# A change to a kernel

A Trainium2 kernel in raw Bass. Each change is traced through the code before it is run; then its result is given, and at the end why.

## The inputs

From the reference program:

~~~python
kernel_name = 'mk_flamingo_gated_d2_seqx_r8_8a2b3d'
~~~

The reference program's inputs, by name, type and shape:

~~~text
x: float32 [16, 64, 256]
ctx_1024: float32 [16, 64, 128]
mask_BxS2_bf1: bool [16, 64]
g_xattn: float32 [2]
g_ffn: float32 [2]
L0_xattn_Wq: float32 [256, 256]
L0_xattn_bq: float32 [256]
L0_xattn_Wk: float32 [128, 256]
L0_xattn_bk: float32 [256]
L0_xattn_Wv: float32 [128, 256]
L0_xattn_bv: float32 [256]
L0_xattn_Wkv_dca: float32 [128, 512]
L0_xattn_bkv_dca: float32 [512]
L0_xattn_qn_w: float32 [16]
L0_xattn_qn_b: float32 [16]
L0_xattn_kn_w: float32 [16]
L0_xattn_kn_b: float32 [16]
L0_xattn_kn_dca_w: float32 [16]
L0_xattn_kn_dca_b: float32 [16]
L0_xattn_Wo: float32 [256, 256]
L0_xattn_bo: float32 [256]
L0_ffn_gate_w: float32 [16, 256]
L0_ffn_Wg: float32 [16, 256, 64]
L0_ffn_Wu: float32 [16, 256, 64]
L0_ffn_Wd: float32 [16, 64, 256]
L0_ffn_sWg: float32 [256, 64]
L0_ffn_sWu: float32 [256, 64]
L0_ffn_sWd: float32 [64, 256]
L0_ffn_shared_gate_w: float32 [256, 1]
L1_xattn_Wq: float32 [256, 2048]
L1_xattn_Wk: float32 [128, 1024]
L1_xattn_Wv: float32 [128, 1024]
L1_xattn_Wo: float32 [2048, 256]
L1_ffn_lut: float32 [16]
L1_ffn_gate_idx: int32 [688, 256]
L1_ffn_up_idx: int32 [688, 256]
L1_ffn_down_idx: int32 [256, 688]
~~~

## The kernel

This version passes the check below. Parts that the changes do not touch are left out, as marked.

~~~python
from contextlib import ExitStack
import numpy as np
import concourse.bass as bass
from concourse import mybir
ALU = mybir.AluOpType
ACT = mybir.ActivationFunctionType
F32 = mybir.dt.float32
F32R = mybir.dt.float32r
BF16 = mybir.dt.bfloat16
I32 = mybir.dt.int32
U32 = mybir.dt.uint32
U8 = mybir.dt.uint8
AX = mybir.AxisListType.X
P = 128
B, S, D = 16, 64, 256
DV = 128
GROUPS = 4
TG = B * S // GROUPS
BG = TG // S
TILES = TG // P
# ... lines 21 to 33 left out
INTER, LUT = 688, 16
FC = -(-INTER // P)
FLAST = INTER - (FC - 1) * P
IG = INTER // GROUPS
DG = D // GROUPS
ROUNDS = (DC * IG, DC * IG, FC * DG)
# ... lines 40 to 58 left out
    def up(self):
        self.n += 1
        return self.sem, 1
    def at(self, g, n):
        return self.sem, g * self.per_group + (n + self.base)
    def last(self, g):
        return self.sem, self.n + self.base
def build(nc, a):
    ctx = ExitStack()
    with ctx:
# ... lines 69 to 72 left out
        def signals(phase, **per_group):
            return {k: Signal(sem(f"{phase}_{k}"), n) for k, n in per_group.items()}
        ps = ctx.enter_context(nc.psum_tensor("ps", [P, 8, 512], F32))[:]
# ... lines 76 to 87 left out
        mask_rows = sb("mask_rows", [P, 2, TG], BF16)
# ... lines 89 to 96 left out
        xT_hi = sb("xT_hi", [P, DC, TG], F32R)
        xT_lo = sb("xT_lo", [P, DC, TG], F32R)
        shared_r = sb("shared_r", [P, 2 * NWA], F32R)
        wB_hi = sb("wB_hi", [P, GROUPS * GB], F32R)
        wB_lo = sb("wB_lo", [P, GROUPS * GB], F32R)
# ... lines 102 to 104 left out
        with nc.sbuf_tensor("workA", [P, 11714], F32) as early, \
                nc.sbuf_tensor("workAr", [P, 4 * TG + 2 * DC * TG + TILES * 32 + 2 * P + NVEC + NVK], F32R) as early_r:
# ... lines 107 to 112 left out
        workr = sb("workr", [P, 8 * TG + NSEL], F32R)
# ... lines 114 to 146 left out
        def wF(w):
            n = DC * FC * P
            return (w[:, 0:n].rearrange("p (c n) -> p c n", c=DC), w[:, n:2 * n].rearrange("p (c n) -> p c n", c=DC),
                    w[:, 2 * n:2 * n + FC * D].rearrange("p (c n) -> p c n", c=FC))
        fg_hi, fu_hi, fd_hi = wF(wB_hi)
        fg_lo, fu_lo, fd_lo = wF(wB_lo)
# ... lines 153 to 172 left out
        Bp = signals("B", dve=12, logits_done=1, shifted=1, exp_ready=1, gate_ready=1, comb_ready=2,
                     combT_done=1, combT_hi=1, combT_lo=1, gu_done=CH, tanh_ready=CH, h1=CH, h2=CH, bc_done=CH,
                     h3=CH, h_hi=CH, h_lo=CH, out_done=1, x_done=TILES, join_done=4, join_hi=4, join_lo=4)
        B_prep_in = sem("B_prep_in")
        C = signals("C", mask_ready=2, ctx_masked=TILES, cx_hi=1, cx_lo=1, q_done=2 * PAIRS1, q_ready=2 * PAIRS1,
                    scores_done=4, maxed=4, shifted=4, exp_ready=4, summed=4, recip_ready=4, probs_ready=4,
                    pT_done=4, pT_hi=4, pT_lo=4, z_done=2 * BG, z_hi=2 * BG, z_lo=2 * BG, out_done=2, x_done=2,
                    bits=4 * 3, level1=8 * 3, chosen=3 * 3, dec_hi=3, dec_lo=3)
        C_nat_in, C_idx_in = sem("C_nat_in"), sem("C_idx_in")
        Dp = signals("D", gu_done=FC, tanh_ready=FC, h1=FC, h3=FC, h_hi=FC, h_lo=FC, out_done=1,
                     x_done=TILES)
        free_at_start = [s.start_at(n) for s, n in ((A["x_done"], 1), (Bp["x_done"], 1), (C["x_done"], 1),
                                                    (Dp["x_done"], 1), (Bp["join_lo"], 1), (Bp["h2"], 3), (Dp["h3"], 3))]
        def front_stats(dve, f, g):
# ... lines 187 to 193 left out
            nc.vector.tensor_scalar(ve, mv[:, :, 1], 1e-5, None, ALU.add).then_inc(*front["var_ready"].up())
        def front_norm(dve, f, g):
            dve.wait_ge(*front["rstd_ready"].at(f, 1))
            for t in range(TILES):
                nc.vector.tensor_scalar(xn[:, t, :], x[:, g * TILES + t, :], mv[:, t, 0:1], rstd[:, t:t + 1],
                                        ALU.subtract, ALU.mult).then_inc(*front["xn_ready"].up())
# ... lines 200 to 218 left out
        def turn(src, to):
            for c in range(DC):
                for t in range(TILES):
                    last = nc.tensor.transpose(ps[:, to, c * TG + t * P:c * TG + (t + 1) * P],
                                               src[:, t, c * P:(c + 1) * P], ident)
            return last
        def front_pe(pe, f, to):
            pe.wait_ge(*front["xn_ready"].at(f, TILES))
            turn(xn, to).then_inc(*front["xT_done"].up())
        def front_upper(act, f, to, hi=xT_hi):
            act.wait_ge(*front["xT_done"].at(f, 1))
            nc.scalar.copy(split_tokens(hi), ps[:, to, :]).then_inc(*front["hi_ready"].up())
        def front_lower(dve, f, to, hi=xT_hi, lo=xT_lo):
            dve.wait_ge(*front["hi_ready"].at(f, 1))
            nc.vector.tensor_tensor(split_tokens(lo), ps[:, to, :], split_tokens(hi).bitcast(F32),
                                    ALU.subtract).then_inc(*front["lo_ready"].up())
# ... lines 235 to 239 left out
        def mm3(out, l_hi, l_lo, r_hi, r_lo, start, stop, loose=False):
            for i, (l, r) in enumerate(((l_hi, r_hi), (l_hi, r_lo), (l_lo, r_hi))):
                last = nc.tensor.matmul(out, l, r, start=start and i == 0, stop=stop and i == 2)
            return last
# ... lines 244 to 250 left out
        v2 = [take(TILES * 8 * 2 * 32).rearrange("p (t k h n) -> p t k h n", t=TILES, k=8, h=2) for _ in range(2)]
# ... lines 252 to 258 left out
        qx = take(2 * DC * TG).rearrange("p (k h n) -> p k h n", h=2, n=S)
        gsum, gssq, gvar, gln, guess, gsq, gfix, grs = (take(64) for _ in range(8))
        smA, rcA = (take(64).rearrange("p (t n) -> p t n", t=TILES) for _ in range(2))
        take_r = carver(workAr)
        ctxm = [take_r(TG).rearrange("p (b n) -> p b n", b=BG) for _ in range(4)]
        aT_hi, aT_lo = (take_r(DC * TG).rearrange("p (c n) -> p c n", c=DC) for _ in range(2))
        neg_maxA = take_r(TILES * 32).rearrange("p (t n) -> p t n", t=TILES)
        ident_A = take_r(P)
        bias_r, bias_sel = take_r(NVEC + NVK), take_r(P)
# ... lines 268 to 270 left out
        def ctx_rows(g, lo, hi):
            return ctx_T[:, bass.ds(g * TG, TG)].rearrange("p (b n) -> p b n", b=BG)[:, :, lo:hi]
        def kv_bank(t):
            return ps[:, KV + t, :]
        def pe_A_kv_main(pe, n, t):
# ... lines 276 to 279 left out
            mm3(kv_bank(t), m[0], m[1], wkv_hi, wkv_lo, True, False)
        def pe_A_kv_last(pe, t):
            m = [c.rearrange("p b n -> p (b n)")[:, t * P:(t + 1) * P] for c in ctxm]
            mm3(kv_bank(t), m[2], m[3], wkvd_hi, wkvd_lo, False, False)
# ... lines 284 to 302 left out
        def pe_A_turn(pe, n):
            for k, to in enumerate((QT, KT)):
# ... lines 305 to 307 left out
                for c in range(DC):
                    for t in range(TILES):
                        last = nc.tensor.transpose(ps[:, to, c * TG + t * P:c * TG + (t + 1) * P],
# ... lines 311 to 332 left out
        def act_A_ctx(act, n):
            for i, (lo, hi) in enumerate(PARTS):
                nc.scalar.copy(ctxm[2 * i][:, :, lo:hi], ctx_rows(n, lo, hi)).then_inc(*A["ctx_hi"].up())
# ... lines 336 to 338 left out
        def act_A_v(act, n):
            for h in range(2):
                nc.scalar.copy(v2[n % 2][:, :, :, h, h * HD0:(h + 1) * HD0],
# ... lines 342 to 358 left out
        def dve_A_ctx(dve, n):
            for i, (lo, hi) in enumerate(PARTS):
                dve.wait_ge(*A["ctx_hi"].at(n, i + 1))
                nc.vector.tensor_tensor(ctxm[2 * i + 1][:, :, lo:hi], ctx_rows(n, lo, hi),
                                        ctxm[2 * i][:, :, lo:hi].bitcast(F32), ALU.subtract
                                        ).then_inc(*A["ctx_lo"].up())
        def dve_A_var(dve, n, order):
            for i, k in enumerate(order):
                dve.wait_ge(*A["squared"].at(n, i + 1))
                nc.vector.tensor_reduce(gssq.rearrange("p (t k h) -> p t k h", t=TILES, k=2)[:, :, k, :],
                                        sq4[:, :, k, :].rearrange("p t (h n) -> p t h n", n=HD0), AX, ALU.add
                                        ).then_inc(*A["dve"].up())
            dve.wait_ge(*A["dve"].at(n, 2))
            nc.vector.tensor_scalar(gvar, gssq, 1.0 / HD0, 1e-6, ALU.mult, ALU.add).then_inc(*A["grp_var"].up())
        def dve_A_scale(dve, n):
# ... lines 374 to 379 left out
            nc.vector.scalar_tensor_tensor(out=grs, in0=gfix, scalar=1.5, in1=guess, op0=ALU.add,
# ... lines 381 to 390 left out
        def dve_A_k(dve, n):
            dve.wait_ge(*A["qT_done"].at(n, 2))
            for i, (lo, hi) in enumerate(PARTS):
                nc.vector.tensor_scalar(kT[:, :, lo:hi], ps[:, KT, :].rearrange("p (k n) -> p k n", n=S)[:, :, lo:hi],
                                        cols[:, 2 + 2 * i:3 + 2 * i], cols[:, 3 + 2 * i:4 + 2 * i],
                                        ALU.mult, ALU.add).then_inc(*A["kT_ready"].up())
# ... lines 397 to 425 left out
        def act_A_probs(act, g, t):
            act.wait_ge(*A["pT_done"].at(g, t + 1))
            nc.scalar.copy(split_tokens(pT[:, t]), split_tokens(ps[:, 2 * t:2 * t + 2, :])
# ... lines 429 to 438 left out
        def act_A_upper(act, g):
            act.wait_ge(*A["pv_done"].at(g, 1))
            nc.scalar.copy(by_batch(aT_hi), attended(g)).then_inc(*A["an_hi"].up())
        def act_A_prep(act, g):
            act.wait_ge(A_prep_in, g * 16 + 16)
            nc.scalar.copy(wB_hi[:, bass.ds(g * GB, GB)], stage[:, 0:GB]).then_inc(*A["prep_hi"].up())
# ... lines 445 to 450 left out
        def dve_A_sum(dve, g, t):
            dve.wait_ge(*A["exp_ready"].at(g, t + 1))
            for i, (lo, hi) in enumerate(PARTS):
                nc.vector.tensor_reduce(smA[:, t, 16 * i:16 * i + 16], probs[:, t, :, lo:hi], AX,
                                        ALU.add).then_inc(*A["summed"].up())
            dve.wait_ge(*A["summed"].at(g, 2 * t + 2))
            nc.vector.reciprocal(rcA[:, t, :], smA[:, t, :]).then_inc(*A["recip_ready"].up())
        def dve_A_lower(dve, g):
            dve.wait_ge(*A["an_hi"].at(g, 1))
            nc.vector.tensor_tensor(by_batch(aT_lo), attended(g), by_batch(aT_hi).bitcast(F32),
                                    ALU.subtract).then_inc(*A["an_lo"].up())
        def dve_A_add(dve, g):
            dve.wait_ge(*A["o_done"].at(g, 1))
            xg = x[:, g * TILES:(g + 1) * TILES, :]
            nc.vector.scalar_tensor_tensor(out=xg, in0=ps[:, out_bank(g), :].rearrange("p (t n) -> p t n", t=TILES),
                                           scalar=tg[:, 0:1], in1=xg, op0=ALU.mult,
                                           op1=ALU.add).then_inc(*A["x_done"].up())
# ... lines 468 to 473 left out
        def pool_A_prep(pool, g, half):
            pool.wait_ge(*A["prep_hi"].at(g, 1))
            r = slice(half * GB // 2, (half + 1) * GB // 2)
            nc.gpsimd.tensor_tensor(wB_lo[:, bass.ds(g * GB, GB)][:, r], stage[:, r],
                                    wB_hi[:, bass.ds(g * GB, GB)][:, r].bitcast(F32), ALU.subtract
                                    ).then_inc(*A["prep_lo"].up())
        def keep_warm(n, bank):
            for _ in range(n):
                nc.tensor.matmul(ps[:, bank, :], shared_r[:, 0:P], shared_r[:, 0:512], start=True, stop=True)
        def pe_A_start(pe):
            pe.wait_ge(wA_hi_ready, 1)
            keep_warm(5, 0)
            front_pe(pe, 0, FRONT_A)
# ... lines 487 to 499 left out
            front_pe(pe, 1, OUT_A)
# ... lines 501 to 504 left out
        def pe_A(pe, g, more):
# ... lines 506 to 513 left out
            if more:
# ... lines 515 to 520 left out
                front_pe(pe, g + 2, FRONT_A)
# ... lines 522 to 536 left out
        def act_A_start(act):
            for half in range(2):
                r = slice(half * S, half * S + S)
                nc.scalar.copy(bias_sel[r].rearrange("p (b n) -> p b n", b=2), bc_mid(ident[r, r], 2)
                               ).then_inc(ident_A_ready, 1)
            front_upper(act, 0, FRONT_A)
            nc.scalar.copy(ident_A, ident).then_inc(ident_A_ready, 1)
            act.wait_ge(centred, 6)
            nc.scalar.copy(bias_r[:, 0:3 * D], bias[:, 0:3 * D]).then_inc(bias_hi_ready, 1)
            act.wait_ge(wA2_in, 16)
            nc.scalar.copy(wA_hi[:, NWC + 2 * D:], stage[:, NWC + 2 * D:NWA]).then_inc(wA_hi_ready, 1)
            act.wait_ge(vec2_in, 16)
            nc.scalar.copy(bias_r[:, b_out], bias[:, b_out]).then_inc(bias_hi_ready, 1)
# ... lines 550 to 555 left out
            nc.scalar.copy(wS_hi, wS_in_raw).then_inc(setup_act, 1)
# ... lines 557 to 583 left out
        def dve_A_start(dve):
            def centre(v, first, n):
                h, mean = v.rearrange("p (h n) -> p h n", n=HD0), gsum[:, 0:n]
                nc.vector.tensor_reduce(mean, h, AX, ALU.add).then_inc(centred, 1)
# ... lines 588 to 590 left out
                nc.vector.tensor_tensor(h, h, bc_last(mean, HD0), ALU.subtract).then_inc(centred, 1)
# ... lines 592 to 600 left out
            nc.vector.tensor_tensor(wA_lo[:, 0:NWC], stage[:, 0:NWC], wA_hi[:, 0:NWC].bitcast(F32),
                                    ALU.subtract).then_inc(wA_lo_ready, 1)
            dve.wait_ge(wv_hi_ready, 1)
            r = slice(NWC, NWC + 2 * D)
            nc.vector.tensor_tensor(wA_lo[:, r], stage[:, r], wA_hi[:, r].bitcast(F32),
                                    ALU.subtract).then_inc(wv_lo_ready, 1)
# ... lines 607 to 612 left out
            nc.vector.tensor_tensor(bias_r[S:P, 0:3 * D], bias[S:P, 0:3 * D], bias_r[S:P, 0:3 * D].bitcast(F32),
                                    ALU.subtract).then_inc(bias_lo_ready, 1)
            dve.wait_ge(bias_hi_ready, 2)
            nc.vector.tensor_tensor(bias_r[S:P, b_out], bias[S:P, b_out], bias_r[S:P, b_out].bitcast(F32),
                                    ALU.subtract).then_inc(bias_lo_ready, 1)
# ... lines 618 to 624 left out
            nc.vector.tensor_tensor(lut_step, lp[:, :, 1], lp[:, :, 0], ALU.subtract).then_inc(setup_dve, 1)
# ... lines 626 to 628 left out
            nc.vector.tensor_tensor(wA_lo[:, r], stage[:, r], wA_hi[:, r].bitcast(F32),
                                    ALU.subtract).then_inc(wA_lo_ready, 1)
# ... lines 631 to 635 left out
        def dve_A(dve, g, more):
# ... lines 637 to 656 left out
            if n + 1 == GROUPS:
                dve.wait_ge(setup_act, 1)
                nc.vector.tensor_tensor(wS_lo, wS_in_raw, wS_hi.bitcast(F32), ALU.subtract).then_inc(setup_dve, 1)
# ... lines 660 to 690 left out
        m8, ixf = (take(TILES * 8).rearrange("p (t n) -> p t n", t=TILES) for _ in range(2))
        ix = take(TILES * 8).bitcast(U32).rearrange("p (t n) -> p t n", t=TILES)
        ex, chosen, wsel = (take(TILES * E).rearrange("p (t n) -> p t n", t=TILES) for _ in range(3))
        comb = take(TILES * (E + 1)).rearrange("p (t n) -> p t n", t=TILES)
        eq = take(TILES * E * TOPK).rearrange("p (t n k) -> p t n k", t=TILES, k=TOPK)
        wsum, wrec, whalf, sgate = (take(TILES) for _ in range(4))
        th, h1, h2, h3 = ([take(TG) for _ in range(3)] for _ in range(4))
        take_r = carver(workr)
        h_hi, h_lo = ([take_r(TG) for _ in range(3)] for _ in range(2))
        comb_rows = take_r(TG)
        combT_hi, combT_lo = comb_rows[0:E + 1], comb_rows[LOWER:LOWER + E + 1]
        sel = take_r((EC + 1) * P).rearrange("p (k n) -> p k n", k=EC + 1)
# ... lines 703 to 709 left out
        def gate_of(k):
            return ps[:, (3, 4, 1)[k % 3], 0:TG]
        def up_of(k):
            return ps[:, (3, 4, 1)[k % 3], TG:2 * TG]
        def spread_of(k):
            return ps[:, (5, 2)[k % 2], 0:TG]
        def gate_B(g, k):
            bank = (6, 5, 4, 1, 0, 3, 1, 4, 3)[k] if g == 0 else (3, 4, 1)[k % 3]
            return ps[:, bank, 0:TG]
        def up_B(g, k):
            bank = (6, 5, 4, 1, 0, 3, 1, 4, 3)[k] if g == 0 else (3, 4, 1)[k % 3]
            return ps[:, bank, TG:2 * TG] if k < EC else ps[F:2 * F, bank, 0:TG]
        def logits_B(g):
            return ps[:, 2 if g else 4, 0:TILES * NL]
        def combT_B(g):
            return ps[0:E + 1, 6, TG:2 * TG]
        def pe_B_logits(pe, g):
            x_split(pe, 4 + g)
            for t in range(TILES):
                for c in range(DC):
                    last = mm3(logits_B(g)[:, t * NL:(t + 1) * NL], xT_hi[:, c, t * P:(t + 1) * P],
                               xT_lo[:, c, t * P:(t + 1) * P], wr_hi[:, c, :], wr_lo[:, c, :], c == 0, c == DC - 1)
            last.then_inc(*Bp["logits_done"].up())
        def pe_B_gate_up(pe, g, k):
            pe.wait_ge(*Bp["h2"].at(g, k - 2))
            if k < EC:
                col = slice(k % 2 * P, k % 2 * P + P)
                for o, w_hi, w_lo in ((gate_B(g, k), eg_hi, eg_lo), (up_B(g, k), eu_hi, eu_lo)):
                    for c in range(DC):
                        last = mm3(o, w_hi[:, k // 2, c, col],
                                   w_lo[:, k // 2, c, col], xT_hi[:, c, :], xT_lo[:, c, :], c == 0, c == DC - 1)
            else:
                for c in range(DC):
                    last = mm3(gate_B(g, k), sgu_hi[:, c, :], sgu_lo[:, c, :], xT_hi[:, c, :],
# ... lines 744 to 759 left out
        def pe_B_down(pe, g, k):
            pe.wait_ge(*Bp["h_hi"].at(g, k + 1))
            pe.wait_ge(*Bp["h_lo"].at(g, k + 1))
            d_hi, d_lo = (ed_hi[:, k // 2, k % 2, :], ed_lo[:, k // 2, k % 2, :]) if k < EC else (sd_hi, sd_lo)
            for t in range(TILES):
                last = mm3(ps[:, 6 + t, 0:D], h_hi[k % 3][:, t * P:(t + 1) * P],
                           h_lo[k % 3][:, t * P:(t + 1) * P], d_hi, d_lo, k == 0, k == EC)
# ... lines 767 to 781 left out
        def pe_AB(pe):
# ... lines 783 to 825 left out
            front_pe(pe, 5, 0)
# ... lines 827 to 833 left out
        def pe_B(pe, g):
# ... lines 835 to 849 left out
            for k in range(5, EC + 1):
# ... lines 851 to 853 left out
                if k == EC:
                    pe.wait_ge(*Bp["join_lo"].at(g, 3))
                    front_pe(pe, 5 + g, 0)
# ... lines 857 to 873 left out
        def act_B_comb(act, g):
            act.wait_ge(*Bp["combT_done"].at(g, 1))
            nc.scalar.copy(combT_hi, combT_B(g)).then_inc(*Bp["combT_hi"].up())
        def act_B_upper(act, g, k):
            act.wait_ge(*Bp["h3"].at(g, k + 1))
            n = rows_B(k)
            nc.scalar.copy(h_hi[k % 3][0:n], h3[k % 3][0:n]).then_inc(*Bp["h_hi"].up())
        def act_B_join(act, g, r):
            act.wait_ge(*Bp["join_done"].at(g, r + 1))
            w = JOIN[r][0][:, bass.ds(g * HG + 2 * (r % 2), 2), :]
            nc.scalar.copy(w, ps[:, 0, :].rearrange("p (h n) -> p h n", h=2)).then_inc(*Bp["join_hi"].up())
# ... lines 885 to 927 left out
        def dve_B_gated(dve, g, k):
            n = rows_B(k)
            dve.wait_ge(*Bp["tanh_ready"].at(g, k + 1))
            nc.vector.scalar_tensor_tensor(out=h1[k % 3][0:n], in0=th[k % 3][0:n], scalar=1.0,
                                           in1=gate_B(g, k)[0:n], op0=ALU.add,
# ... lines 933 to 941 left out
        def dve_B_join(dve, g, r):
            dve.wait_ge(*Bp["join_hi"].at(g, r + 1))
            hi, lo = (w[:, bass.ds(g * HG + 2 * (r % 2), 2), :] for w in JOIN[r])
            nc.vector.tensor_tensor(lo, ps[:, 0, :].rearrange("p (h n) -> p h n", h=2),
                                    hi.bitcast(F32), ALU.subtract).then_inc(*Bp["join_lo"].up())
# ... lines 947 to 950 left out
        def dve_B_choice(dve, g):
# ... lines 952 to 956 left out
            nc.vector.tensor_tensor(ex, lgs[:, :, 0:E], m8[:, :, 0:1].broadcast_to([P, TILES, E]),
                                    ALU.subtract).then_inc(*Bp["shifted"].up())
# ... lines 959 to 967 left out
            nc.vector.tensor_reduce(chosen, eq, AX, ALU.add).then_inc(*Bp["dve"].up())
        def dve_B_weights(dve, g):
# ... lines 970 to 973 left out
            nc.vector.tensor_reduce(wsum, wsel, AX, ALU.add).then_inc(*Bp["dve"].up())
# ... lines 975 to 981 left out
            nc.vector.tensor_scalar(comb[:, :, E], sgate, 0.25, 0.25, ALU.mult, ALU.add).then_inc(*Bp["comb_ready"].up())
        def dve_B_comb(dve, g):
            dve.wait_ge(*Bp["combT_hi"].at(g, 1))
            nc.vector.tensor_tensor(combT_lo, combT_B(g), combT_hi.bitcast(F32),
                                    ALU.subtract).then_inc(*Bp["combT_lo"].up())
        def dve_B_add(dve, g):
            dve.wait_ge(*Bp["out_done"].at(g, 1))
            for t in range(TILES):
                xt = x[:, g * TILES + t, :]
                nc.vector.scalar_tensor_tensor(out=xt, in0=ps[:, 6 + t, 0:D], scalar=tg[:, 1:2], in1=xt,
                                               op0=ALU.mult, op1=ALU.add).then_inc(*Bp["x_done"].up())
# ... lines 993 to 1050 left out
        def pool_B(pool, g):
            front_pool(pool, 5 + g)
            for k in range(EC + 1):
                n = rows_B(k)
                pool.wait_ge(*Bp["h_hi"].at(g, k + 1))
                nc.gpsimd.tensor_tensor(h_lo[k % 3][0:n], h3[k % 3][0:n], h_hi[k % 3][0:n].bitcast(F32),
                                        ALU.subtract).then_inc(*Bp["h_lo"].up())
# ... lines 1058 to 1064 left out
        qt = take(PAIRS1 * 2 * TG).rearrange("p (j b h n) -> p j b h n", j=PAIRS1, b=BG, h=2)
        pC = take(2 * 512).rearrange("p (s k n) -> p s k n", s=2, k=8)
        smC, rcC = (take(4 * 8).rearrange("p (s n) -> p s n", s=4) for _ in range(2))
        bits = take(4 * RMAX).bitcast(I32).rearrange("p (b n) -> p b n", b=4)
        lev = take(8 * RMAX).rearrange("p (j n) -> p j n", j=8)
        take_r = carver(workr)
        pT_hi, pT_lo = (take_r(TILES * 512).rearrange("p (t n) -> p t n", t=TILES) for _ in range(2))
        cx_hi, cx_lo = (take_r(TILES * DV).rearrange("p (t n) -> p t n", t=TILES) for _ in range(2))
        ident_r = take_r(P)
        neg_max = take_r(4 * 8).rearrange("p (s n) -> p s n", s=4)
        z_hi, z_lo = (shared_r[:, i * HALF * TG:(i + 1) * HALF * TG].rearrange("p (h n) -> p h n", h=HALF)
# ... lines 1076 to 1083 left out
        ctx_g = stage[:, sum(ROUNDS):sum(ROUNDS) + TG]
# ... lines 1085 to 1088 left out
        def shape_r(v, r):
            return v.rearrange("p (c n) -> p c n", c=DC if r < 2 else FC)
        def pe_C_query(pe, g, n):
            if n >= 2:
                pe.wait_ge(*C["q_ready"].at(g, n - 1))
            for h in range(2):
                hh = 2 * n + h
                for c in range(DC):
                    last = mm3(q_of(n)[:, h * TG:(h + 1) * TG], wM_hi[:, hh, c * DV:(c + 1) * DV],
# ... lines 1098 to 1104 left out
        def pe_C(pe, g, more):
# ... lines 1106 to 1154 left out
            def output(u, t, heads):
# ... lines 1156 to 1159 left out
                for h in heads:
                    hh = u * HALF + h
                    last = mm3(ps[:, 2, t * D:(t + 1) * D], z_hi[:, h, t * P:(t + 1) * P],
# ... lines 1163 to 1188 left out
            front_pe(pe, 9 + g, 3)
# ... lines 1190 to 1196 left out
            else:
                for k in range(3):
                    pe_D_gate_up(pe, 0, k)
            output(1, 0, every)
            output(1, 1, every)
        def act_C_query(act, g, n):
            act.wait_ge(*C["q_done"].at(g, n + 1))
            nc.scalar.copy(qt[:, n % PAIRS1].rearrange("p b h n -> p h b n"),
                           q_of(n).rearrange("p (h b n) -> p h b n", h=2, b=BG)
                           ).then_inc(*C["q_ready"].up())
        def act_C_context(act, g):
            act.wait_ge(*C["ctx_masked"].at(g, TILES))
            nc.scalar.copy(split_tokens(cx_hi), split_tokens(ctx_n)).then_inc(*C["cx_hi"].up())
# ... lines 1210 to 1213 left out
        def act_C(act, g, more):
# ... lines 1215 to 1220 left out
            def upper_probs(u):
                for s in range(2):
                    act.wait_ge(*C["pT_done"].at(g, 2 * u + s + 1))
                    dst = pT_hi.rearrange("p t (j n) -> p t j n", j=PAIRS1)[:, :, 2 * s:2 * s + 2, :]
                    nc.scalar.copy(dst.rearrange("p t j n -> p j t n"),
                                   ps[:, TURNED[u][s], :].rearrange("p (j t n) -> p j t n", j=2, t=2)
                                   ).then_inc(*C["pT_hi"].up())
            def upper_z(u, k):
# ... lines 1229 to 1231 left out
                nc.scalar.copy(z_hi[:, :, k * S:(k + 1) * S],
# ... lines 1233 to 1239 left out
            def upper_decoded(r):
                act.wait_ge(*C["chosen"].at(g, 3 * r + 3))
                nc.scalar.copy(decoded((fg_hi, fu_hi, fd_hi), g, r), shape_r(lev[:, 0, 0:ROUNDS[r]], r)
# ... lines 1243 to 1253 left out
            upper_z(0, 0)
            upper_z(0, 1)
            upper_z(0, 2)
            upper_z(0, 3)
            upper_decoded(0)
            exps(1, 0)
            level1(1, (5, 6))
            exps(1, 1)
            level1(1, (7,))
            upper_probs(1)
            front_upper(act, 9 + g, 3)
            if more:
                upper_z(1, 0)
                upper_z(1, 1)
                upper_z(1, 2)
                upper_z(1, 3)
                upper_decoded(1)
                act.wait_ge(*C["scores_done"].at(g, 3))
                act_C_query(act, g + 1, 0)
                level1(2, (5,))
                act_C_query(act, g + 1, 1)
                act.wait_ge(*C["scores_done"].at(g, 4))
                level1(2, (6,))
                act_C_query(act, g + 1, 2)
                level1(2, (7,))
                act_C_query(act, g + 1, 3)
                act_C_context(act, g + 1)
                upper_decoded(2)
            else:
                for k in range(BG):
                    upper_z(1, k)
                upper_decoded(1)
                act_D_tanh(act, 0, 0)
                act_D_tanh(act, 0, 1)
# ... lines 1288 to 1293 stand in the diff
                                    .broadcast_to([1, 2, TG]), -1.0, MASKED, ALU.add, ALU.mult
                                    ).then_inc(*C["mask_ready"].up())
            nc.vector.tensor_copy(ctx_g, ctx_T[:, bass.ds(g * TG, TG)]).then_inc(*C["mask_ready"].up())
            dve.wait_ge(C_nat_in, g * 16 + 16)
            for t in range(TILES):
                nc.vector.tensor_scalar(ctx_n[:, t, :], ctx_n[:, t, :], mask_n[:, bass.ds(g * TILES + t, 1)], None,
                                        ALU.mult).then_inc(*C["ctx_masked"].up())
            dve.wait_ge(*C["cx_hi"].at(g, 1))
            nc.vector.tensor_tensor(split_tokens(cx_lo), split_tokens(ctx_n), split_tokens(cx_hi).bitcast(F32),
                                    ALU.subtract).then_inc(*C["cx_lo"].up())
        def dve_C(dve, g, more):
            def top(u, s):
                n = 2 * u + s
                dve.wait_ge(*C["scores_done"].at(g, n + 1))
                sc = ps[:, 3 + s, :].rearrange("p (k n) -> p k n", k=8)
                nc.vector.tensor_reduce(neg_max[:, n, :], sc, AX, ALU.max, negate=True).then_inc(*C["maxed"].up())
            def sums(u, s):
                n = 2 * u + s
                dve.wait_ge(*C["exp_ready"].at(g, n + 1))
                nc.vector.tensor_reduce(smC[:, n, :], pC[:, s], AX, ALU.add).then_inc(*C["summed"].up())
                dve.wait_ge(*C["summed"].at(g, n + 1))
                nc.vector.reciprocal(rcC[:, n, :], smC[:, n, :]).then_inc(*C["recip_ready"].up())
            def lower_probs(u):
                for s in range(2):
                    dve.wait_ge(*C["pT_hi"].at(g, 2 * u + s + 1))
                    lo, hi = (v.rearrange("p t (j n) -> p t j n", j=PAIRS1)[:, :, 2 * s:2 * s + 2, :]
                              .rearrange("p t j n -> p j t n") for v in (pT_lo, pT_hi))
                    nc.vector.tensor_tensor(lo, ps[:, TURNED[u][s], :].rearrange("p (j t n) -> p j t n", j=2, t=2),
                                            hi.bitcast(F32), ALU.subtract).then_inc(*C["pT_lo"].up())
            def lower_z(u, k):
                dve.wait_ge(*C["z_hi"].at(g, u * BG + k + 1))
                nc.vector.tensor_tensor(z_lo[:, :, k * S:(k + 1) * S],
                                        z_of(u * BG + k, more).rearrange("p (h n) -> p h n", h=HALF),
                                        z_hi[:, :, k * S:(k + 1) * S].bitcast(F32),
                                        ALU.subtract).then_inc(*C["z_lo"].up())
            def add(u):
                dve.wait_ge(*C["out_done"].at(g, u + 1))
                if u:
                    dve.wait_ge(*C["x_done"].at(g, 1))
                xg = x[:, bass.ds(g * TILES, TILES), :]
                nc.vector.scalar_tensor_tensor(out=xg, in0=ps[:, 2, :].rearrange("p (t n) -> p t n", t=TILES),
                                               scalar=tg[:, 2:3], in1=xg, op0=ALU.mult,
                                               op1=ALU.add).then_inc(*C["x_done"].up())
# ... lines 1337 to 1348 left out
                dve.wait_ge(*C["level1"].at(g, 8 * r + 8))
                for i in steps:
                    step = 1 << i
                    left, right = (lev[:, k::2 * step, 0:n] for k in (0, step))
                    m = bits[:, i + 1:i + 2, 0:n].broadcast_to([P, 4 // step, n])
                    if i:
                        dve.wait_ge(*C["chosen"].at(g, 3 * r + i))
                    else:
                        dve.wait_ge(*C["bits"].at(g, 4 * r + 4))
                    dve.sem_inc(waited, 1)
                    nc.vector.copy_predicated(left, m, right).then_inc(*C["chosen"].up())
            every = (0, 1, 2, 3)
            top(0, 0)
            take_bits(0, every)
            top(0, 1)
            sums(0, 0)
            front_norm(dve, 9 + g, after(g))
            sums(0, 1)
            choose(0, (0,))
            if more:
                front_stats(dve, 10 + g, after(g + 1))
            lower_probs(0)
            choose(0, (1,))
            top(1, 0)
            choose(0, (2,))
            take_bits(1, (0,))
            lower_z(0, 0)
            lower_z(0, 1)
            top(1, 1)
            sums(1, 0)
            lower_z(0, 2)
            lower_z(0, 3)
            sums(1, 1)
# ... lines 1382 to 1392 stand in the diff
            else:
# ... lines 1394 to 1402 stand in the diff
                    pool.wait_ge(*C["recip_ready"].at(g, n + 1))
                    nc.gpsimd.tensor_tensor(pC[:, s], pC[:, s], bc_last(rcC[:, n, :], S),
                                            ALU.mult).then_inc(*C["probs_ready"].up())
            def level1(r, steps):
                n = ROUNDS[r]
                pool.wait_ge(*C["bits"].at(g, 4 * r + 1))
                if r and steps[0] == 0:
                    pool.wait_ge(*C["dec_lo"].at(g, r))
                pool.sem_inc(waited, 1)
                for j in steps:
                    nc.gpsimd.tensor_scalar(lev[:, j, 0:n], bits[:, 0, 0:n], lut_step[:, j:j + 1],
                                            lut[:, 2 * j:2 * j + 1], ALU.mult, ALU.add).then_inc(*C["level1"].up())
            def lower(r):
                pool.wait_ge(*C["dec_hi"].at(g, r + 1))
                nc.gpsimd.tensor_tensor(decoded((fg_lo, fu_lo, fd_lo), g, r), shape_r(lev[:, 0, 0:ROUNDS[r]], r),
                                        decoded((fg_hi, fu_hi, fd_hi), g, r).bitcast(F32),
                                        ALU.subtract).then_inc(*C["dec_lo"].up())
            front_pool(pool, 9 + g)
            level1(0, range(POOL_LEVEL1))
            scale(0)
            level1(1, range(1, POOL_LEVEL1))
            lower(0)
            level1(1, (0,))
            scale(1)
# ... lines 1427 to 1432 stand in the diff
            sp.dma_start(ctx_n, a["ctx_n"][0:TILES].rearrange("t p n -> p t n")).then_inc(C_nat_in, 16)
            sp.dma_start(idx, a["idx"][0:1].rearrange("o p n -> p (o n)")).then_inc(C_idx_in, 16)
        def sp_C(sp, g, more):
            sp.wait_ge(C_nat_in, g * 16 + 16)
            sp.sem_inc(waited, 1)
            sp.wait_ge(*C["cx_lo"].at(g, 1))
            sp.sem_inc(waited, 1)
            if more:
                sp.dma_start(ctx_n, a["ctx_n"][bass.ds((g + 1) * TILES, TILES)].rearrange("t p n -> p t n")
                             ).then_inc(C_nat_in, 16)
            sp.wait_ge(C_idx_in, g * 16 + 16)
            sp.sem_inc(waited, 1)
            sp.wait_ge(*C["bits"].at(g, 4 * 3))
            sp.sem_inc(waited, 1)
            if more:
                sp.dma_start(idx, a["idx"][bass.ds(g + 1, 1)].rearrange("o p n -> p (o n)")).then_inc(C_idx_in, 16)
# ... lines 1449 to 1457 stand in the diff
        def pe_D_gate_up(pe, g, k):
            hi, lo = xT_D(g)
            pe.wait_ge(*Dp["h3"].at(g, k - 2))
            for o, w_hi, w_lo in ((gate_of(k), fg_hi, fg_lo), (up_of(k), fu_hi, fu_lo)):
                for c in range(DC):
                    last = mm3(o, w_hi[:, c, k * P:(k + 1) * P],
                               w_lo[:, c, k * P:(k + 1) * P], hi[:, c, :], lo[:, c, :], c == 0, c == DC - 1)
            last.then_inc(*Dp["gu_done"].up())
        def pe_D_down(pe, g, k):
            n = rows_D(k)
            if k == 0:
                pe.wait_ge(*Dp["x_done"].at(g, 0))
# ... lines 1470 to 1486 stand in the diff
            if more:
                x_split(pe, 13 + g)
                pe_D_gate_up(pe, g + 1, 0)
            pe_D_down(pe, g, FC - 2)
            if more:
                pe_D_gate_up(pe, g + 1, 1)
            pe_D_down(pe, g, FC - 1)
        def act_D_tanh(act, g, k):
            n = rows_D(k)
            act.wait_ge(*Dp["gu_done"].at(g, k + 1))
            nc.scalar.activation(fth[k % 3][0:n], gate_of(k)[0:n], ACT.Tanh,
                                 scale=0.5).then_inc(*Dp["tanh_ready"].up())
# ... lines 1499 to 1508 stand in the diff
                    front_upper(act, 13 + g, 0, xT_D(g + 1)[0])
            if more:
                act_D_tanh(act, g + 1, 0)
            act_D_upper(act, g, FC - 1)
            if more:
                act_D_upper(act, g + 1, 0)
                act_D_tanh(act, g + 1, 1)
                act_D_upper(act, g + 1, 1)
        def dve_D_hidden(dve, g, k):
            n = rows_D(k)
            dve.wait_ge(*Dp["tanh_ready"].at(g, k + 1))
            nc.vector.scalar_tensor_tensor(out=fh1[k % 3][0:n], in0=fth[k % 3][0:n], scalar=1.0,
# ... lines 1521 to 1526 stand in the diff
        def dve_D(dve, g, more):
            if more:
                front_stats(dve, 13 + g, g + 1)
# ... lines 1530 to 1537 stand in the diff
                dve_D_hidden(dve, g + 1, 1)
            dve.wait_ge(*Dp["out_done"].at(g, 1))
            for t in range(TILES):
# ... lines 1541 to 1554 stand in the diff
                         x[:, bass.ds(g * TILES, TILES), :]).then_inc(out_done, 16)
        block = ctx.enter_context(nc.Block())
        @block.sync
        def _(sp):
            xr = a["x"].rearrange("t p n -> p t n")
            sp.dma_start(stage[:, 0:NWC], a["wA"][:, 0:NWC]).then_inc(wA1_in, 16)
            sp.dma_start(x[:, 0:TILES, :], xr[:, 0:TILES, :]).then_inc(x0_in, 16)
            sp.dma_start(stage[:, NWC:NWA], a["wA"][:, NWC:NWA]).then_inc(wA2_in, 16)
            sp.dma_start(const, a["const"]).then_inc(const_in, 16)
            sp.dma_start(gates, a["gates"].partition_broadcast(P)).then_inc(gates_in, 16)
            sp.dma_start(ctx_T[:, 0:TG], a["ctx_T"][:, 0:TG]).then_inc(ctxT0_in, 16)
            for to, v in ((b_q, slice(0, D)), (b_out, slice(D, 2 * D))):
                sp.dma_start(bias[:, to], a["vec"][v].partition_broadcast(P)
                             ).then_inc(vec2_in if to is b_out else vec_in, 16)
            for b in range(2):
                for (lo, hi), v in zip(PARTS, (a["vec_main"], a["vec_last"])):
                    sp.dma_start(bias[b * S + lo:b * S + hi, b_kv], v.partition_broadcast(hi - lo)
                                 ).then_inc(vec_in, 16)
            sp.dma_start(cols, a["cols"]).then_inc(cols_in, 16)
            sp.dma_start(x[:, TILES:2 * TILES, :], xr[:, TILES:2 * TILES, :]).then_inc(x1_in, 16)
            sp.dma_start(ctx_T[:, TG:], a["ctx_T"][:, TG:]).then_inc(ctxT_in, 16)
            sp.dma_start(x[:, 2 * TILES:, :], xr[:, 2 * TILES:, :]).then_inc(x_in, 16)
            sp.dma_start(lut, a["lut"].partition_broadcast(P)).then_inc(lut_in, 16)
            sp.dma_start(mask_row8, a["mask_row"]).then_inc(mask_in, 16)
            sp.dma_start(mask_n8, a["mask_n"]).then_inc(mask_in, 16)
            sp.dma_start(wS_in_raw, a["wS"]).then_inc(wS_in, 16)
            sp.dma_start(sel_raw, a["sel"]).then_inc(sel_in, 16)
            sp.wait_ge(wA_lo_ready, 1)
            sp.wait_ge(wv_lo_ready, 1)
            for g in range(GROUPS):
                sp_A(sp, g)
            sp.wait_ge(setup_dve, 6)
            for g in range(GROUPS):
                sp_B(sp, g)
# ... lines 1589 to 1596 left out
        def _(pe):
# ... lines 1598 to 1613 left out
        def _(act):
            act.wait_ge(centred, 3)
            nc.scalar.copy(wA_hi[:, 0:NWC], stage[:, 0:NWC]).then_inc(wA_hi_ready, 1)
# ... lines 1617 to 1621 left out
            nc.scalar.copy(wA_hi[:, r], stage[:, r]).then_inc(wv_hi_ready, 1)
# ... lines 1623 to 1634 left out
            nc.scalar.copy(ident_r, ident).then_inc(ident_ready, 1)
# ... lines 1636 to 1642 left out
        def _(dve):
            for signal, n in free_at_start:
                dve.sem_inc(signal, n)
            dve_A_start(dve)
            dve.wait_ge(tg_ready, 1)
            for g in range(GROUPS - 1):
                dve_A(dve, g, True)
            dve_AB(dve)
            for g in range(1, GROUPS):
                dve_B(dve, g)
            pad = [w[:, :, INTER:FC * P].bitcast(F32) for w in (fg_hi, fg_lo, fu_hi, fu_lo)]
            for w in pad:
                nc.vector.memset(w, 0.0).then_inc(setup_dve, 1)
            dve.wait_ge(mask_cleared, 1)
            front_stats(dve, 9, 1)
            dve_C_context(dve, 0)
            for g in range(GROUPS - 1):
                dve_C(dve, g, True)
            dve_C(dve, GROUPS - 1, False)
            for g in range(GROUPS):
                dve_D(dve, g, g + 1 < GROUPS)
        @block.gpsimd
        def _(pool):
            nc.gpsimd.memset(expo, -0.5).then_inc(setup_pool, 1)
            nc.gpsimd.memset(workAr[:, 0:4 * TG].bitcast(F32), 0.0).then_inc(setup_pool, 1)
            for v in v2:
                nc.gpsimd.memset(v.rearrange("p t k h n -> p (t k h n)"), 0.0).then_inc(setup_pool, 1)
            pool.wait_ge(setup_pool, 4)
            pool_A_start(pool)
            for g in range(GROUPS):
                pool_A(pool, g, g + 1 < GROUPS)
            for g in range(GROUPS):
                pool_B(pool, g)
# ... lines 1676 to 1683 stand in the diff
            for key, s in phase.items():
                assert s.n == times * s.per_group, (name, key, s.n, s.per_group)
def laid_out(i):
    f = {}
    f["x"] = i["x"].reshape(GROUPS * TILES, P, D)
    c = i["ctx_1024"].reshape(B * S, DV)
    f["ctx_T"] = c.T
    f["ctx_n"] = c.reshape(GROUPS * TILES, P, DV)
    def chunks(w):
        return w.reshape(-1, P, w.shape[1]).transpose(1, 0, 2).reshape(P, -1)
    def by_head(w):
        return w.reshape(w.shape[:-1] + (H0, 2, HD0)).swapaxes(-3, -2).reshape(w.shape)
    wkv = by_head(np.concatenate([i["L0_xattn_Wk"], i["L0_xattn_Wv"]], axis=1))
    wkv = np.stack([wkv.reshape(DV, 2, D), i["L0_xattn_Wkv_dca"].reshape(DV, 2, D)], axis=2).reshape(DV, -1)
    f["wA"] = np.concatenate([chunks(i["L0_xattn_Wq"]), wkv, chunks(i["L0_xattn_Wo"])], axis=1)
    f["vec"] = np.concatenate([i["L0_xattn_bq"], i["L0_xattn_bo"]])
    bkv = by_head(np.concatenate([i["L0_xattn_bk"], i["L0_xattn_bv"]]))
    f["vec_main"], f["vec_last"] = bkv, i["L0_xattn_bkv_dca"]
    f["cols"] = np.stack([np.tile(i[f"L0_xattn_{n}"], P // HD0)
                          for n in ("qn_w", "qn_b", "kn_w", "kn_b", "kn_dca_w", "kn_dca_b")], axis=1)
    f["gates"] = np.stack([i["g_xattn"], i["g_ffn"]], axis=1).reshape(-1)
    parts = []
    for w in (i["L0_ffn_Wg"], i["L0_ffn_Wu"]):
        parts.append(w.reshape(GROUPS, 4, DC, P, F).transpose(0, 3, 2, 1, 4).reshape(GROUPS, P, -1))
    parts.append(i["L0_ffn_Wd"].reshape(GROUPS, 2, P, D).transpose(0, 2, 1, 3).reshape(GROUPS, P, -1))
    f["wB"] = np.concatenate(parts, axis=2)
    sgu = chunks(np.concatenate([i["L0_ffn_sWg"], i["L0_ffn_sWu"]], axis=1))
    sd = np.concatenate([i["L0_ffn_sWd"], np.zeros_like(i["L0_ffn_sWd"])])
    router = np.concatenate([i["L0_ffn_gate_w"].T, i["L0_ffn_shared_gate_w"],
                             np.zeros_like(i["L0_ffn_shared_gate_w"])], axis=1)
    f["wS"] = np.concatenate([sgu, sd, chunks(router)], axis=1)
    q = i["L1_xattn_Wq"].reshape(D, GROUPS, HG, HD1).transpose(1, 3, 2, 0).reshape(GROUPS, P, -1)
    k, v = (i[n].reshape(DV, GROUPS, HG // 2, HD1).transpose(1, 3, 2, 0).reshape(GROUPS, P, -1)
# ... lines 1717 to 1719 left out
    up = [i[n].T.reshape(DC, P, GROUPS, IG).transpose(2, 1, 0, 3).reshape(GROUPS, P, -1)
          for n in ("L1_ffn_gate_idx", "L1_ffn_up_idx")]
    d = i["L1_ffn_down_idx"].T
    d = np.concatenate([d, np.zeros((FC * P - INTER, D), d.dtype)]).reshape(FC, P, GROUPS, DG)
# ... lines 1724 to 1752 left out
~~~

## The check

Each version is built for the chip and then run in the instruction-level simulator with its race detector on. The run must end, and the outputs must be finite and agree with the reference within bounds. A version can fail by a data race, a semaphore race, a deadlock, NaN or inf, wrong values, a read of memory that it has not written, or a refusal by the build. The simulator fills memory that was never written with NaN and refuses most reads of bytes that still belong to an earlier tile.

## Change 1, to the kernel above

~~~diff
--- before.py
+++ after.py
@@ -1288,6 +1288,7 @@
                 level1(2, (5, 6, 7))
                 act_D_upper(act, 0, 0)
                 act_D_upper(act, 0, 1)
+                act_D_tanh(act, 0, 2)
                 upper_decoded(2)
         def dve_C_context(dve, g):
             nc.vector.tensor_scalar(mask_rows[0:1], mask_row8[:, bass.ds(g * TG, TG)].unsqueeze(1)
@@ -1382,11 +1383,14 @@
             take_bits(1, (1, 2, 3))
             lower_probs(1)
             front_lower(dve, 9 + g, 3)
+            if not more:
+                add(0)
             choose(1, (0, 1, 2))
             take_bits(2, (0,))
             for k in range(BG):
                 lower_z(1, k)
-            add(0)
+            if more:
+                add(0)
             take_bits(2, (1, 2, 3))
             if more:
                 dve_C_context(dve, g + 1)
@@ -1394,9 +1398,11 @@
                 dve_D_hidden(dve, 0, 0)
                 dve_D_hidden(dve, 0, 1)
             choose(2, (0, 1, 2))
+            if not more:
+                dve_D_hidden(dve, 0, 2)
             add(1)
             dve.wait_ge(*C["x_done"].at(g, 2))
-        def pool_C(pool, g):
+        def pool_C(pool, g, more):
             def scale(u):
                 for s in range(2):
                     n = 2 * u + s
@@ -1427,6 +1433,9 @@
             level1(2, range(1, POOL_LEVEL1))
             lower(1)
             level1(2, (0,))
+            if not more:
+                pool_D_lower(pool, 0, 0)
+                pool_D_lower(pool, 0, 1)
             lower(2)
             pool.wait_ge(*C["dec_lo"].at(g, 3))
         def sp_C_start(sp):
@@ -1449,9 +1458,11 @@
         take = carver(work)
         fth, fh1, fh3 = ([take(TG) for _ in range(3)] for _ in range(3))
         take_r = carver(workr)
-        fh_hi, fh_lo = ([take_r(TG) for _ in range(3)] for _ in range(2))
+        fh_hi, fh_lo = ([take_r(TG) for _ in range(4)] for _ in range(2))
         def rows_D(k):
             return P
+        def slot_D(g, k):
+            return (g * FC + k) % 4
         xT_odd = [shared_r[:, i * DC * TG:(i + 1) * DC * TG].rearrange("p (c n) -> p c n", c=DC) for i in range(2)]
         def xT_D(g):
             return (xT_odd if g % 2 else (xT_hi, xT_lo))
@@ -1470,17 +1481,23 @@
             pe.wait_ge(*Dp["h_hi"].at(g, k + 1))
             pe.wait_ge(*Dp["h_lo"].at(g, k + 1))
             for t in range(TILES):
-                last = mm3(ps[:, 6 + t, 0:D], fh_hi[k % 3][0:n, t * P:(t + 1) * P],
-                           fh_lo[k % 3][0:n, t * P:(t + 1) * P], fd_hi[0:n, k, :], fd_lo[0:n, k, :],
+                last = mm3(ps[:, 6 + t, 0:D], fh_hi[slot_D(g, k)][0:n, t * P:(t + 1) * P],
+                           fh_lo[slot_D(g, k)][0:n, t * P:(t + 1) * P], fd_hi[0:n, k, :], fd_lo[0:n, k, :],
                            k == 0, k == FC - 1)
             if k == FC - 1:
                 last.then_inc(*Dp["out_done"].up())
         def pe_D(pe, g, more):
-            for k in range(2, FC):
-                if g or k > 2:
-                    pe_D_gate_up(pe, g, k)
-                else:
-                    pe.wait_ge(*C["dec_lo"].at(GROUPS, 0))
+            if g == 0:
+                pe_D_gate_up(pe, g, 3)
+                pe_D_gate_up(pe, g, 4)
+                pe.wait_ge(*C["dec_lo"].at(GROUPS, 0))
+                for k in range(3):
+                    pe_D_down(pe, g, k)
+                front_pe(pe, 13 + g, 0)
+                pe_D_gate_up(pe, g, 5)
+                pe_D_down(pe, g, 3)
+            for k in range(2, FC) if g else ():
+                pe_D_gate_up(pe, g, k)
                 pe_D_down(pe, g, k - 2)
                 if more and k == FC - 2:
                     front_pe(pe, 13 + g, 0)
@@ -1499,10 +1516,11 @@
         def act_D_upper(act, g, k):
             n = rows_D(k)
             act.wait_ge(*Dp["h3"].at(g, k + 1))
-            nc.scalar.copy(fh_hi[k % 3][0:n], fh3[k % 3][0:n]).then_inc(*Dp["h_hi"].up())
+            nc.scalar.copy(fh_hi[slot_D(g, k)][0:n], fh3[k % 3][0:n]).then_inc(*Dp["h_hi"].up())
         def act_D(act, g, more):
             for k in range(2, FC):
-                act_D_tanh(act, g, k)
+                if g or k > 2:
+                    act_D_tanh(act, g, k)
                 if k > 2:
                     act_D_upper(act, g, k - 1)
                 if more and k == FC - 2:
@@ -1521,6 +1539,8 @@
                                            in1=gate_of(k)[0:n], op0=ALU.add,
                                            op1=ALU.mult).then_inc(*Dp["h1"].up())
             dve.wait_ge(*Dp["h1"].at(g, k + 1))
+            if k >= 3:
+                dve.wait_ge(*Dp["h_lo"].at(g, k - 2))
             nc.vector.scalar_tensor_tensor(out=fh3[k % 3][0:n], in0=fh1[k % 3][0:n], scalar=0.5,
                                            in1=up_of(k)[0:n], op0=ALU.mult,
                                            op1=ALU.mult).then_inc(*Dp["h3"].up())
@@ -1530,8 +1550,9 @@
             for k in range(2, FC):
                 if more and k == FC - 1:
                     front_lower(dve, 13 + g, 0, *xT_D(g + 1))
-                dve_D_hidden(dve, g, k)
-                if more and k == 2:
+                if g or k > 2:
+                    dve_D_hidden(dve, g, k)
+                if more and k == 3 - bool(g):
                     front_norm(dve, 13 + g, g + 1)
             if more:
                 dve_D_hidden(dve, g + 1, 0)
@@ -1541,14 +1562,16 @@
                 xt = x[:, g * TILES + t, :]
                 nc.vector.scalar_tensor_tensor(out=xt, in0=ps[:, 6 + t, 0:D], scalar=tg[:, 3:4], in1=xt,
                                                op0=ALU.mult, op1=ALU.add).then_inc(*Dp["x_done"].up())
+        def pool_D_lower(pool, g, k):
+            n, i = rows_D(k), slot_D(g, k)
+            pool.wait_ge(*Dp["h_hi"].at(g, k + 1))
+            nc.gpsimd.tensor_tensor(fh_lo[i][0:n], fh3[k % 3][0:n], fh_hi[i][0:n].bitcast(F32),
+                                    ALU.subtract).then_inc(*Dp["h_lo"].up())
         def pool_D(pool, g, more):
-            for k in range(FC):
-                if more and k == 2:
+            for k in range(0 if g else 2, FC):
+                if more and k == 3:
                     front_pool(pool, 13 + g)
-                n = rows_D(k)
-                pool.wait_ge(*Dp["h_hi"].at(g, k + 1))
-                nc.gpsimd.tensor_tensor(fh_lo[k % 3][0:n], fh3[k % 3][0:n], fh_hi[k % 3][0:n].bitcast(F32),
-                                        ALU.subtract).then_inc(*Dp["h_lo"].up())
+                pool_D_lower(pool, g, k)
         def sp_D(sp, g):
             sp.wait_ge(*Dp["x_done"].at(g, TILES))
             sp.dma_start(a["out"][bass.ds(g * TILES, TILES)].rearrange("t p n -> p t n"),
@@ -1676,8 +1699,8 @@
             pool.wait_ge(setup_dve, 6)
             pool.wait_ge(*Bp["x_done"].at(GROUPS, 0))
             for g in range(GROUPS - 1):
-                pool_C(pool, g)
-            pool_C(pool, GROUPS - 1)
+                pool_C(pool, g, True)
+            pool_C(pool, GROUPS - 1, False)
             for g in range(GROUPS):
                 pool_D(pool, g, g + 1 < GROUPS)
         for name, phase, times in (("A", A, GROUPS), ("B", Bp, GROUPS), ("C", C, GROUPS), ("D", Dp, GROUPS)):
~~~

### Trace

1. Hunks, in order.
   - `act_C` tail: adds `act_D_tanh(act, 0, 2)`, which reads bank 1 and writes fth[2].
   - `dve_C` last group: `add(0)` (bank 2, x) moves ahead of `choose(1)`.
   - `dve_C` end: adds `dve_D_hidden(dve, 0, 2)` after `choose(2)`.
   - `pool_C`: takes `more`, and adds `pool_D_lower(0,0)` and `(0,1)` after `level1(2,(0,))`.
   - fh_hi and fh_lo go from 3 to 4 slots in workr, indexed by `slot_D`.
   - `pe_D_down` uses the new slots.
   - `pe_D` for g=0 is reordered, and the `dec_lo` wait now follows gate/up 3 and 4.
   - `act_D` and `act_D_upper`: new slots, and tanh 2 is skipped for g=0.
   - `dve_D_hidden`: new wait on `h_lo` when k>=3.
   - `dve_D`: skips k=2 for g=0, and `front_norm` moves to k=3 there.
   - `pool_D`: starts at 2 for g=0, and `front_pool` moves to k==3.
   - The calls pass `more`.

2. Space. TG=256, so fh_hi is workr 0..1024 and fh_lo is 1024..2048. workr holds 8*256+NSEL, so it fits. In phase C the same words are pT_hi and pT_lo. Can the pool write fh_lo[0] and fh_lo[1] while PE still reads pT_lo? The pool waits on h_hi, which follows h3 of hidden(0,0). DVE issues that after `lower_z(1, 3)`, whose wait is z_hi 8, and z_hi follows z_done. PE has therefore read the probabilities.

3. fth[2], fh1[2] and fh3[2] are work words 512..768, 1280..1536 and 2048..2304. They land on qt or pC, or on takes in the omitted lines just before those. bits and lev start later: qt 2048 + pC 1024 + smC/rcC 64 = 3136 at the least. qt and pC are last read before the z products of u=1. gu_done 3 gates the tanh. The live lev of round 2 is untouched.

4. `add(0)` early: can it wait for an `out_done` that needs a later DVE step? z_hi/z_lo is one buffer for both halves, so output(0) must finish before upper_z(1,·) may write it. Its inputs, z_lo(0,·), come before this point on DVE. The exact PE lines are left out, but nothing printed makes output(0) need `choose(1)`. Bank 2 is taken again only by output(1).

5. Is fh3 overwritten too soon? hidden(0,3) writes fh3[0] and waits h_lo(0,1), so lower(0,0) is complete. hidden(g,5) waits h_lo(g,3). hidden(g+1,0) writes fh3[0], which lower(g,3) reads. It needs tanh(g+1,0), hence gate/up(g+1,0), which PE issues after down(g,3), and that one waits h_lo(g,4). hidden(g+1,1) goes the same way through down(g,4), and hidden(g+1,2) through down(g,5). All are ordered.

6. fh_hi slots. upper(0,4) writes slot 0, read by down(0,0). In `act_D` it comes after tanh(0,5), which needs gate/up 5, issued after downs 0..2. The Trainium skill's TensorE page has matmuls complete in program order, so slot 0 is free. upper(1,0) uses slot 6%4=2, last read by down(0,2), and tanh(1,0) is behind down(0,3). upper(1,1) uses slot 3 and is behind down(0,4). The lo slots follow h_hi.

7. Deadlock check.
   - g=0: gate/up 3 needs h3 >= 4 (base 3), which is hidden 0. Gate/up 4 needs >= 5, which is hidden 1. Both run in the tail of dve_C. Down 2 needs upper(0,2), which follows tanh(0,3) and hidden(0,2); both can run. front_norm follows hidden(0,3), which needs nothing after gate/up 3 and h_lo 1. The pool runs lower(0,2) and then front_pool.
   - g=1: DVE stops in front_norm after hidden 2. The pool reaches front_pool after lower(1,2), which needs upper(1,2), tanh(1,3) and gate/up 3 (hidden 0). None of these needs front_norm.
   - Pool: level1(2,(0,)) precedes pool_D_lower, so `choose(2)` is not starved. No cycle exists.

8. Banks. Gate/up 3 takes bank 3 after hidden 0, 4 takes bank 4 after hidden 1, and 5 takes bank 1 after h3 >= 6, hidden 2. Gate/up(1,0) takes bank 3 after h3 >= 7, hidden(0,3). No pair overlaps.

9. The moved `pe.wait_ge(*C["dec_lo"].at(GROUPS, 0))`. It used to stand before gate/up 3; now gate/up 3 and 4 go first. Which weight columns do they read? `fg_hi[:, c, k * P:(k + 1) * P]` gives 0..384 for k=0..2, 384..512 for k=3 and 512..640 for k=4. IG = 688/4 = 172, and the host splits the indices by `reshape(DC, P, GROUPS, IG)`, so group 3 decodes columns 516..688 (the body of `decoded` is left out). The tail products k=0..2 need no group 3 columns and neither does k=3. k=4 does.

10. What orders group 3's decodes before gate/up 4?
    - fg_lo: pool `lower(0)` precedes `scale(1)`, whose probs_ready PE had to pass.
    - fg_hi and fu_hi: ACT issues `upper_decoded(0)` and `upper_decoded(1)` before tanh(0,0), and h3 of hidden 0 follows that.
    - fu_lo: pool `lower(1)` comes after `scale(1)` and `level1(2, range(1, POOL_LEVEL1))`. Its increment is dec_lo 2 of the group.

11. Does h3 >= 5 imply `lower(1)`? hidden(0,1) waits on tanh_ready and h1, and the new h_lo wait applies only for k >= 3. DVE before it ran `choose(1)` (level1 of round 1), take_bits(2), lower_z and add(0). None of these needs dec_lo. `choose(2)`, which needs level1(2,(0,)) and through `if r and steps[0] == 0` dec_lo 2, is issued after hidden(0,1). ACT needs only `chosen`, `bits` or h3 on that path. The h_lo waits, which would carry it, stand in pe_D_down, behind gate/up 4. output(1,·) depends on z alone as far as is printed.

12. Could an unseen line close it? The seven lines between `front_pe(pe, 9 + g, 3)` and the `else:` are left out. The `else:` branch itself is printed and opens straight with `for k in range(3)`, with no decode wait. A wait there would have to sit in the path shared with `more`, where the queries have no use for it. The printed lines therefore leave pool `lower(1)` writing fu_lo columns 516..640 while PE's gate/up(0,4) reads them, with nothing ordering the pair. By timing the pool probably finishes first, so values may well be right, but the access is unordered.

13. Weighing. Slots, banks, counts and progress all hold. The open place is the SBUF read of fu_lo in gate/up(0,4) against pool `lower(1)`, caused by moving the dec_lo wait behind it. The forecast is a data race report, with doubt only from the omitted PE lines in `pe_C`.

Verdict before the run: it fails with a data race (chance of passing: 36 in 100).

### Result

The version failed with a data race.

~~~text
RaceCondition: Single-core race (core 0)
READ(wB_lo) without proper synchronization with prior op WRITE(wB_lo) which is Pool instruction #180, but this READ is only synchronized with Pool instructions through #175.
Prior Instruction I-6310 :  PL TensorTensor wait:S[C_dec_hi]>=11 out=[dt.float32r@wB_lo_set+2052:[[6144, 128], [768, 2], [1, 172]]] in=[dt.float32@work_set+4672:[[7800, 128], [1, 344]], dt.float32@wB_hi_set+2052:[[6144, 128], [768, 2], [1, 172]]] op=AluOpType.subtract  update:S[C_dec_lo]++1
Current Instruction I-3282 :  PE Matmult out=[dt.float32@ps_set+2304:[[4096, 128], [1, 256]]] in=[dt.float32r@xT_hi_set:[[512, 128], [1, 256]], dt.float32r@wB_lo_set+2048:[[6144, 128], [1, 128]]] start_tensor_calc=False stop_tensor_calc=False tile_size=(128, 128) tile_position=(0, 0) 
~~~

## Trying a fix

Steps 9 to 12 found it: `PE Matmult` reads `wB_lo_set+2048`, fu_lo column 512; Pool's write under `S[C_dec_hi]>=11`, group 3's `lower(1)`, starts at +2052, column 516. Gate/up 4 must first wait for dec_lo 11; gate/up 3 ends at column 512 and can stay early.

~~~diff
--- before.py
+++ after.py
@@ -1490,4 +1490,5 @@
             if g == 0:
                 pe_D_gate_up(pe, g, 3)
+                pe.wait_ge(*C["dec_lo"].at(GROUPS - 1, 2))
                 pe_D_gate_up(pe, g, 4)
                 pe.wait_ge(*C["dec_lo"].at(GROUPS, 0))
~~~

The wait asks for 3 * 3 + 2 = 11, the increment of `lower(1)`, so both decoded rounds that gate/up 4 reads have landed. `lower(2)` raises the count only after Pool's own wait for 11 in `level1(2, (0,))`. `lower(1)` needs `choose(1)` and ACT's decode, neither of which needs gate/up 4, so no deadlock is expected. The later wait for 12 still guards the down products. The main doubt is a race elsewhere that this first report hid. Chance of passing: 83 in 100.

The patched version passed the check.

The run confirms that the wait for 11 ends the reported race, that the wait can be met and that the check finds no other fault behind it; the patched version was not run on a chip. The patch cures the fault and asks for no more than `lower(1)`. It gives up the overlap of gate/up 4 with that subtraction, while gate/up 3 still goes ahead of both decode waits.

## Why change 1 failed

The deciding rule is in the code and the message: no semaphore path joined the write and the read. Before the change, `pe.wait_ge(*C["dec_lo"].at(GROUPS, 0))` stood ahead of gate/up 3 and 4 and supplied one. The `h3` waits that remained ahead of gate/up 4 bring DVE and ACT order, none with `lower(1)`.

The Trainium skill's architecture page calls unsynchronised access to the same memory a real hazard, so a chip could multiply stale low parts. Not run there.

The trace in hindsight. The forecast was right, by the real cause. Steps 9 to 11 decided it. Two side remarks are false and change nothing. First, step 11 says that none of the DVE steps before `hidden(0, 1)` needs `dec_lo`, but `choose(1)` needs `level1(1, (0,))`, which by `if r and steps[0] == 0` waits for `dec_lo` 1, that is `lower(0)`. None of them needs `dec_lo` 2, which is what the argument uses. Second, step 11 says that ACT needs only `chosen`, `bits` or h3 on that path, but `act_D_tanh` waits for `gu_done`; the `gu_done` counts for k = 0 and 1 do not bring `lower(1)` either. Step 10's claim that PE had passed `probs_ready` rested on left-out PE lines; ordering through Pool instruction 175, likely the last product of `scale(1)`, agrees with it. Step 12 guessed that the seven omitted lines hold no decode wait, and the message settles that none there reaches `lower(1)`. Step 3 allowed for takes ahead of `qt`; the message's `work_set+4672` equals 3136+4·384, so there are none. Step 4's ordering of `output(0, ...)` also rested on left-out lines; the patched version, which keeps the early `add(0)`, passed.

To carry over. When products are hoisted above a wait that covered several producers, work out which columns each hoisted product reads and find, for every producer of those columns, another wait that reaches it. Here the high parts had one through `h3`, and the low part of the up weights, written by `lower(1)` on Pool, had none.
